# A change to a kernel

A Trainium2 kernel in raw Bass. Each change is traced through the code before it is run; then its result is given, and at the end why.

## The inputs

From the reference program:

~~~python
kernel_name = 'mk_seq_postln_d1_jaxref_r8_d9f477'
~~~

The reference program's inputs, by name, type and shape:

~~~text
L0_attn_u: float32 [4, 1024, 256]
L0_attn_W_in: float32 [1288, 256]
L0_attn_conv_w: float32 [768, 1, 4]
L0_attn_conv_b: float32 [768]
L0_attn_dt_bias: float32 [8]
L0_attn_A_log: float32 [8]
L0_attn_D: float32 [8]
L0_attn_norm_w: float32 [512]
L0_attn_W_out: float32 [256, 512]
L0_ffn_gate_w: float32 [16, 256]
L0_ffn_sgate_w: float32 [1, 256]
L0_ffn_w13: float32 [16, 352, 256]
L0_ffn_w2: float32 [16, 256, 176]
L0_ffn_shared_gate_up_w: float32 [1408, 256]
L0_ffn_shared_down_w: float32 [256, 704]
~~~

## The kernel

This version passes the check below. Parts that the changes do not touch are left out, as marked.

~~~python
from contextlib import ExitStack
import concourse.bass as bass
from concourse import mybir
F32 = mybir.dt.float32
I32 = mybir.dt.int32
U32 = mybir.dt.uint32
ALU = mybir.AluOpType
ACT = mybir.ActivationFunctionType
AX = mybir.AxisListType
P = 128
DM = 256
KD = DM // P
DI = 512
KI = DI // P
NS = 128
NH = 8
HD = DI // NH
CONV = DI + 2 * NS
NG = CONV // P
GB, GC = KI, KI + 1
TAPS = 4
HALO = TAPS - 1
PROJ = 2 * DI + 2 * NS + NH
BATCH, SEQ = 4, 1024
CH = SEQ // P
NC = BATCH * CH
BLK = 512
QB = BLK // P
NE = 16
TOPK = 4
FI = 176
HF = FI // 2
NSL = 704 // FI
REGION = NC * P + P
TILES = NC * TOPK + NE
RING = 4
YROW = DM + 2 * TOPK
ODD = YROW + 1
XW = ODD + 1
EPS = 1e-5
RANK = DM
TOT = RANK + NE
START = 1
def met(count):
    return START + count
def primed(count):
    return 16 + count
def prime(pool, kept, sems):
    for j, s in enumerate(sems):
        pool.dma_start(kept.spare[j:j + 1, :], kept.padrow[0:1, 0:1]).then_inc(s, 16)
def start(nc, sems):
    with nc.Block() as block:
        @block.sync
        def _(sp):
            for s in sems:
                sp.sem_inc(s, START)
class Steps:
    def __init__(self, eng, sem, base=0):
        self.eng, self.sem, self.base, self.n = eng, sem, base, 0
    def done(self, ins, apart=False):
        self.n += 1
        ins.then_inc(self.sem, 1)
        self.eng.wait_ge(self.sem, self.base + self.n)
        if apart:
            waits_end(self.eng)
def waits_end(eng):
    eng.nop(nofuse=True)
class Kept:
    def __init__(self, x_rows, y_rows, base, spare, ident, ones, half, padrow, iota_e, reg0, place, w13, banks):
        self.x_rows, self.y_rows, self.base, self.spare = x_rows, y_rows, base, spare
        self.ident, self.ones, self.half, self.padrow, self.iota_e = ident, ones, half, padrow, iota_e
        self.reg0, self.place, self.w13, self.banks = reg0, place, w13, banks
def bc(ap, where, shape):
    return ap.unsqueeze(where).to_broadcast(shape)
def build(nc, uT, u, w_in, conv_w, conv_b, dt_bias, a_log, d_skip, norm_w, w_out, gate, up, down, out):
    with ExitStack() as whole:
        def keep(name, shape, dt=F32):
            return whole.enter_context(nc.sbuf_tensor(name, shape, dt))
        kept = Kept(
            x_rows=nc.dram_tensor("x_rows", (NE * REGION + P, XW), F32, kind="Internal").ap(),
            y_rows=nc.dram_tensor("y_rows", (NC * P * TOPK + 2 * P, DM), F32, kind="Internal").ap(),
            base=nc.dram_tensor("base", (NC * P, DM), F32, kind="Internal").ap(),
            spare=nc.dram_tensor("spare", (2, 1), F32, kind="Internal").ap(),
            ident=keep("ident", [P, P]),
            ones=keep("ones", [P, P]),
            half=keep("half", [P, 1]),
            padrow=keep("padrow", [P, XW]),
            iota_e=keep("iota_e", [P, NE]),
            reg0=keep("reg0", [P, NE]),
            place=keep("place", [P, NE]),
            w13=keep("w13", [P, NE * KD * 2 * FI]),
            banks=[whole.enter_context(nc.psum_tensor(f"bank{i}", [P, 512], F32)) for i in range(8)],
        )
        mamba(nc, kept, uT, u, w_in, conv_w, conv_b, dt_bias, a_log, d_skip, norm_w, w_out, gate, up, down)
        experts(nc, kept, down)
        combine(nc, kept, out)
def mamba(nc, kept, uT, u, w_in, conv_w, conv_b, dt_bias, a_log, d_skip, norm_w, w_out, gate, up, down):
    ident, ones, half, place = kept.ident, kept.ones, kept.half, kept.place
    PA, PX, PG, PD, PY, PO = kept.banks[0:2], kept.banks[2], kept.banks[3], kept.banks[4:6], kept.banks[6], kept.banks[7]
    with ExitStack() as ctx:
        def sb(name, shape, dt=F32):
            return ctx.enter_context(nc.sbuf_tensor(name, shape, dt))
        looped = []
        def sem(name):
            looped.append(once(name))
            return looped[-1]
        def once(name):
            return ctx.enter_context(nc.semaphore(name))
# ... lines 109 to 121 left out
        before = sb("before", [P, P])
# ... lines 123 to 135 left out
        E = sb("E", [P, NH, P])
        M = sb("M", [P, NH, P])
# ... lines 138 to 178 left out
        hT = sb("hT", [HF, 2, 2, P])
        loaded = once("loaded")
        consts = once("consts")
        setup = once("setup")
        uT_in = [sem("uT_in0"), sem("uT_in1")]
        u_in = [sem("u_in0"), sem("u_in1")]
        scattered = [once("scattered0"), once("scattered1")]
        acc_out = [sem("acc_out0"), sem("acc_out1")]
        w13_in = once("w13_in")
        padded = once("padded_end")
        pa_made = sem("pa_made")
        raw_in = sem("raw_in")
# ... lines 191 to 239 left out
        hT_ready = sem("hT_ready")
# ... lines 241 to 244 left out
        LOADS = 14
        CONSTS = 11
        DVE_BASE = 1 + 15 + NG * (TAPS - 1)
        DVE_TURN = 15 + 2 * NG * (TAPS - 1) + CH * (11 + 3) + CH + CH - 1
        POOL_BASE = 5
        POOL_TURN = CH + CH - 1
        def at(c, w=P):
            return slice(c * w, c * w + w)
        def heads(ap):
            return ap.rearrange("p (h d) -> p h d", h=NH)
        def over(ap):
            return bc(ap, 2, [P, NH, HD])
# ... lines 257 to 269 left out
        PA_TURN = len(plans[True])
        assert PA_TURN % 2 == 0 and NG % 2 == 0 and CH - QB == NG - 2
        kinds = {"raw": (raw_in, NG, 2 * NG), "up": (h_ready, 0, CH * NSL)}
        def bank_of(key, more):
            return PA[plans[more].index(key) % 2]
# ... lines 275 to 283 left out
        def turns(eng, turn):
            with eng.Fori(0, BATCH - 1) as b:
                turn(b, True)
            turn(BATCH - 1, False)
        start(nc, looped)
        with nc.Block() as block:
            @block.sync
            def _(sp):
                for t, src in ((win, w_in), (cw, conv_w), (cb, conv_b), (dtb, dt_bias), (ah, a_log),
                               (dsk, d_skip), (nw, norm_w), (wout, w_out), (gw, gate), (sdn, down[:, NE:])):
                    sp.dma_start(t[:], src).then_inc(loaded, 16)
                for s in range(NSL):
                    sp.dma_start(sup[:, s], up[:, NE + s]).then_inc(loaded, 16)
                for k in range(2):
                    sp.dma_start(uTb[:, k], uT[:, :, k * BLK:(k + 1) * BLK]).then_inc(uT_in[k], 16)
                def turn(b, more):
                    for c in range(CH + 1):
                        if c < CH:
                            sp.wait_ge(res_ready, met(b * CH + max(c - 1, 0)))
                            sp.dma_start(ut[:, c % 2], u[bass.ds(b * SEQ + c * P, P), :]).then_inc(u_in[c % 2], 16)
                        if more and c in (QB - 1, CH - 1):
                            k = c // QB
                            sp.wait_ge(z_made, met(b * CH + c + 1))
                            sp.dma_start(uTb[:, k], uT[:, :, bass.ds((b + 1) * SEQ + k * BLK, BLK)]).then_inc(uT_in[k], 16)
                        if c:
                            sp.wait_ge(acc_ready, met(b * CH + c))
                            sp.dma_start(kept.base[bass.ds(b * SEQ + (c - 1) * P, P), :],
                                         acc[:, (c - 1) % 2]).then_inc(acc_out[(c - 1) % 2], 16)
                    part = NE // BATCH * KD * 2 * FI
                    sp.dma_start(kept.w13[:, bass.ds(b * part, part)],
                                 up[:, bass.ds(b * (NE // BATCH), NE // BATCH)].rearrange("p e k n -> p (e k n)")).then_inc(w13_in, 16)
                sp.wait_ge(consts, CONSTS)
                turns(sp, turn)
                sp.dma_start(kept.x_rows[NE * REGION:NE * REGION + P, :], kept.padrow[:]).then_inc(padded, 16)
                for j in range(2):
                    sp.wait_ge(acc_out[j], met(NC // 2 * 16))
                sp.wait_ge(padded, 16)
                sp.wait_ge(w13_in, BATCH * 16)
            @block.gpsimd
            def _(pool):
                pool.memset(ident[:], 0.0).then_inc(pool_own, 1)
                pool.memset(incl[:], 1.0).then_inc(pool_own, 1)
                pool.memset(later[:], 1.0).then_inc(pool_own, 1)
                pool.memset(before[:], 1.0).then_inc(pool_own, 1)
                pool.memset(ones[:], 1.0).then_inc(consts, 1)
                pool.memset(half[:], -0.5).then_inc(consts, 1)
                pool.memset(kept.padrow[:], 0.0).then_inc(pool_own, 1)
                pool.iota(kept.iota_e[:], [[1, NE]], base=0, channel_multiplier=0,
                          allow_small_or_imprecise_dtypes=True).then_inc(consts, 1)
                pool.iota(tok_p[:], [[0, 1]], base=0, channel_multiplier=1,
                          allow_small_or_imprecise_dtypes=True).then_inc(consts, 1)
                pool.wait_ge(pool_own, POOL_BASE)
                pool.memset(kept.padrow[:, ODD:XW], float(P)).then_inc(consts, 1)
                pool.memset(kept.padrow[:, DM + TOPK:DM + 2 * TOPK], -1.0).then_inc(consts, 1)
                pool.iota(kept.padrow[:, YROW:ODD], [[0, 1]], base=NC * P * TOPK, channel_multiplier=1,
                          allow_small_or_imprecise_dtypes=True).then_inc(consts, 1)
                pool.affine_select(out=ident[:], in_=ident[:], compare_op=ALU.not_equal, fill=1.0, base=0,
                                   pattern=[[-1, P]], channel_multiplier=1).then_inc(consts, 1)
                pool.affine_select(out=incl[:], in_=incl[:], compare_op=ALU.is_ge, fill=0.0, base=0,
                                   pattern=[[1, P]], channel_multiplier=-1).then_inc(consts, 1)
                pool.affine_select(out=later[:], in_=later[:], compare_op=ALU.is_ge, fill=0.0, base=-1,
                                   pattern=[[-1, P]], channel_multiplier=1).then_inc(consts, 1)
                pool.affine_select(out=before[:], in_=before[:], compare_op=ALU.is_ge, fill=0.0, base=-1,
                                   pattern=[[1, P]], channel_multiplier=-1).then_inc(consts, 1)
                pool.wait_ge(consts, CONSTS)
                pool.wait_ge(loaded, 16 * LOADS)
                prime(pool, kept, scattered)
                def spread(b, c):
                    pool.wait_ge(dA_ready, met(b + 1))
                    pool.wait_ge(diff_made, met((b * CH + c) * 2))
                    pool.tensor_tensor(dAw[:], bc(incl[:], 1, [P, NH, P]),
                                       bc(dA[:, at(c, NH)], 2, [P, NH, P]), ALU.mult).then_inc(dAw_ready, 1)
                def turn(b, more):
                    own = Steps(pool, pool_own, POOL_BASE + b * POOL_TURN)
                    for c in range(CH + 1):
# ... lines 359 to 376 left out
                        if c:
                            pool.wait_ge(slot_ready, met(b * CH + c))
                            waits_end(pool)
                            for j in range(TOPK):
                                pool.indirect_dma_start(
                                    kept.x_rows,
                                    bass.IndirectOffsetOnAxis(ap=sloti[:, (c - 1) % 2, j:j + 1].bitcast(U32), axis=0),
                                    x1[:, (c - 1) % 2], None).then_inc(scattered[(c - 1) % 2], 16)
                        if c < CH:
                            pool.wait_ge(ss_ready, met(b * CH + c + 1))
# ... lines 387 to 400 left out
                def project(bank, k, g):
                    for d in range(KD):
                        mm = pe.matmul(bank[:], win[:, d, at(NG - 2 + g)], uTb[:, k, d, :], start=d == 0, stop=d == KD - 1)
                    mm.then_inc(pa_made, 1)
# ... lines 405 to 559 left out
                def conv_silu(b, k, g):
                    act.wait_ge(conv_made, met((b * 2 + k) * NG + g + 1))
                    act.activation(xc[:, k, g], xc[:, k, g], ACT.Silu).then_inc(xc_ready, 1)
                def dt_exponent(b):
                    act.wait_ge(dt_abs, met(b + 1))
                    act.activation(dtw[:, 2], dtw[:, 1], ACT.Exp).then_inc(dt_exp, 1)
                def decays(b):
                    act.wait_ge(sums_made, met(b + 1))
                    act.activation(dec[:].rearrange("p a n -> p (a n)"), PX[:, CH * NH:4 * CH * NH], ACT.Exp).then_inc(dec_ready, 1)
                def turn(b, more):
                    def made(key):
                        return NG + b * PA_TURN + plans[more].index(key) + 1
                    def raw_turn(k, g):
                        key = ("raw", k, g)
                        raw_copy(bank_of(key, more), b + 1 - k, k, g, made(key))
# ... lines 575 to 658 left out
            def _(dve):
# ... lines 660 to 710 left out
                def weigh_inputs(b):
                    dve.wait_ge(dec_ready, met(b + 1))
                    dve.wait_ge(xs_ready, met(b * CH))
                    dve.tensor_tensor(din[:], dec[:, 1], dts[:], ALU.mult).then_inc(din_ready, 1)
                def turn(b, more):
# ... lines 716 to 747 left out
                        dve.tensor_tensor(hb[:, s % 2], gs[:, s % 2], bank_of(("up", c, s), more)[:, FI:2 * FI],
                                          ALU.mult).then_inc(h_ready, 1)
                    for c in range(CH + 1):
# ... lines 751 to 809 left out
                        if c < CH:
# ... lines 811 to 817 left out
                            own.done(dve.bn_aggr(mv[:], bst[:]))
                            dve.tensor_scalar(vare[:], mv[:, 1:2], EPS, None, ALU.add).then_inc(var_ready, 1)
                            dve.wait_ge(std_ready, met(n + 1))
                            dve.wait_ge(scattered[c % 2], primed((b * (CH // 2) + c // 2) * 16 * TOPK))
                            dve.tensor_scalar(x1[:, c % 2, 0:DM], res[:], mv[:, 0:1], rstd[:], ALU.subtract,
                                              ALU.mult).then_inc(x1_ready, 1)
# ... lines 824 to 840 left out
                turns(dve, turn)
                dve.wait_ge(scattered[0], primed(NC // 2 * TOPK * 16))
                dve.wait_ge(scattered[1], primed(NC // 2 * TOPK * 16))
def experts(nc, kept, down):
    pX, pU, pH, pO = (kept.banks[2 * j:2 * j + 2] for j in range(4))
    w13 = kept.w13
    with ExitStack() as ctx:
        def sb(name, shape, dt=F32):
            return ctx.enter_context(nc.sbuf_tensor(name, shape, dt))
        def sem(name):
            return ctx.enter_context(nc.semaphore(name))
        w2 = sb("w2", [HF, NE * 2 * DM])
        free = sb("free", [P, NE], I32)
        cnt = sb("cnt", [P, NE])
        cnti = sb("cnti", [P, NE], I32)
# ... lines 856 to 858 left out
        jump = sb("jump", [P, NE])
        tile_no = sb("tile_no", [P, TILES])
        past = sb("past", [P, TILES, NE])
        pastj = sb("pastj", [P, TILES, NE])
        expert = sb("expert", [P, TILES])
        jumped = sb("jumped", [P, TILES])
        row = sb("row", [P, TILES])
        table = sb("table", [P, 3, TILES], I32)
# ... lines 867 to 869 left out
        pair = sb("pair", [P, RING, 2, TOPK])
        chosen = sb("chosen", [P, RING, 2])
        y_row = sb("y_row", [P, RING], I32)
        xT = sb("xT", [P, 2, KD, P])
        gs = sb("gse", [P, 2, FI])
        hb = sb("hbe", [P, 2, FI])
        hT = sb("hTe", [HF, 2, 2, P])
        yo = sb("yo", [P, 2, DM])
        w2_in = sem("w2_in")
        nums = sem("nums")
        own_sem = sem("layout_own")
        free_ready = sem("free_ready")
        padded = sem("padded")
        table_ready = sem("table_ready")
        x_in = [sem(f"x_in{j}") for j in range(RING)]
        picked = sem("picked")
        xT_made = sem("xT_made_e")
        xT_ready = sem("xT_ready_e")
        u_made = sem("u_made")
        gs_ready = sem("gs_ready_e")
        h_ready = sem("h_ready_e")
        hT_made = sem("hT_made_e")
        hT_ready = sem("hT_ready_e")
        d_made = sem("d_made")
        yo_ready = sem("yo_ready")
        scattered = [sem("scattered0_e"), sem("scattered1_e")]
        LAYOUT = 10
        def pad(eng, experts_of):
            eng.wait_ge(free_ready, 1)
            for e in experts_of:
                at_row = eng.value_load(free[0:1, e:e + 1], min_val=0, max_val=NE * REGION - P)
                eng.dma_start(kept.x_rows[bass.ds(at_row, P), :], kept.padrow[:]).then_inc(padded, 16)
        def turns(eng, step):
            for k in range(RING):
                step(k, k, 0, True)
            with eng.Fori(1, TILES // RING) as i:
                for k in range(RING):
                    step(RING * i + k, k, i, False)
        with nc.Block() as block:
            @block.sync
            def _(sp):
                for e in range(0, NE, 4):
                    sp.dma_start(w2[:, e * 2 * DM:(e + 4) * 2 * DM],
                                 down[:, e:e + 4].rearrange("p e k n -> p (e k n)")).then_inc(w2_in, 16)
                pad(sp, range(0, NE, 2))
                sp.wait_ge(table_ready, 3)
                sp.wait_ge(padded, NE * 16)
                def load(t, k, turn, first):
                    at_row = sp.value_load(table[0:1, 2, bass.ds(t, 1)], min_val=0, max_val=NE * REGION)
                    if not first:
                        sp.wait_ge(xT_made, t - RING + 1)
                        sp.wait_ge(picked, t - RING + 1)
                    sp.dma_start(xr[:, k], kept.x_rows[bass.ds(at_row, P), :]).then_inc(x_in[k], 16)
                turns(sp, load)
            @block.gpsimd
            def _(pool):
                pool.iota(tile_no[:], [[1, TILES]], base=0, channel_multiplier=0,
                          allow_small_or_imprecise_dtypes=True).then_inc(nums, 1)
                pool.memset(ones_e[:], 1.0).then_inc(nums, 1)
                pool.iota(nth[:], [[1, TOPK]], base=0, channel_multiplier=0,
                          allow_small_or_imprecise_dtypes=True).then_inc(nums, 1)
                prime(pool, kept, scattered)
                def scatter(t, k, turn, first):
                    pool.wait_ge(yo_ready, t + 1)
                    waits_end(pool)
                    pool.indirect_dma_start(
                        kept.y_rows, bass.IndirectOffsetOnAxis(ap=y_row[:, k:k + 1].bitcast(U32), axis=0),
                        yo[:, k % 2], None).then_inc(scattered[k % 2], 16)
                turns(pool, scatter)
                pool.wait_ge(scattered[0], primed(TILES // 2 * 16))
                pool.wait_ge(scattered[1], primed(TILES // 2 * 16))
            @block.tensor
            def _(pe):
                pe.wait_ge(table_ready, 3)
                pe.wait_ge(w2_in, NE // 4 * 16)
                def up_column(t):
                    return pe.value_load(table[0:1, 0, bass.ds(t, 1)], min_val=0, max_val=(NE - 1) * KD * 2 * FI)
                def down_column(t):
                    return pe.value_load(table[0:1, 1, bass.ds(t, 1)], min_val=0, max_val=(NE - 1) * 2 * DM)
                def turn_rows(t, k, turn):
                    pe.wait_ge(x_in[k], turn * 16 + 16)
                    for d in range(KD):
                        mm = pe.transpose(pX[k % 2][:, d * P:(d + 1) * P], xr[:, k, d * P:(d + 1) * P], kept.ident[:])
                    mm.then_inc(xT_made, 1)
                def go_up(t, k, column):
                    pe.wait_ge(xT_ready, t + 1)
                    for d in range(KD):
                        mm = pe.matmul(pU[k % 2][:, 0:2 * FI], xT[:, k % 2, d],
                                       w13[:, bass.ds(column + d * 2 * FI, 2 * FI)], start=d == 0, stop=d == KD - 1)
                    mm.then_inc(u_made, 1)
                def turn_hidden(t, k):
                    pe.wait_ge(h_ready, t + 1)
                    for j in range(2):
                        mm = pe.transpose(pH[k % 2][0:HF, j * P:(j + 1) * P], hb[:, k % 2, j * HF:(j + 1) * HF], kept.ident[:])
                    mm.then_inc(hT_made, 1)
                def go_down(t, k, column, first=False):
                    pe.wait_ge(hT_ready, t + 1)
                    if not first:
                        pe.wait_ge(yo_ready, t - 1)
                    for j in range(2):
                        mm = pe.matmul(pO[k % 2][:, 0:DM], hT[:, k % 2, j], w2[:, bass.ds(column + j * DM, DM)],
                                       start=j == 0, stop=j == 1)
                    mm.then_inc(d_made, 1)
                turn_rows(0, 0, 0)
                for k in range(RING):
                    if k >= 2:
                        go_down(k - 2, k - 2, down_column(k - 2), first=True)
                    if k >= 1:
                        turn_hidden(k - 1, k - 1)
                    go_up(k, k, up_column(k))
                    turn_rows(k + 1, (k + 1) % RING, (k + 1) // RING)
                def four(turn, last):
                    down_at = down_column(RING * turn - 2)
                    for k in range(RING):
                        t = RING * turn + k
                        go_down(t - 2, (k - 2) % RING, down_at)
                        up_at = up_column(t)
                        turn_hidden(t - 1, (k - 1) % RING)
                        go_up(t, k, up_at)
                        if k < RING - 1:
                            down_at = down_column(t - 1)
                        if not (last and k == RING - 1):
                            turn_rows(t + 1, (k + 1) % RING, turn + (k + 1) // RING)
                with pe.Fori(1, TILES // RING - 1) as turn:
                    four(turn, False)
                four(TILES // RING - 1, True)
                go_down(TILES - 2, 2, down_column(TILES - 2))
                turn_hidden(TILES - 1, 3)
                go_down(TILES - 1, 3, down_column(TILES - 1))
            @block.scalar
            def _(act):
                def copy_rows(t, k):
                    act.wait_ge(xT_made, t + 1)
                    act.copy(xT[:, k % 2].rearrange("p k t -> p (k t)"), pX[k % 2][:, 0:DM]).then_inc(xT_ready, 1)
                def copy_hidden(t, k, first=False):
                    act.wait_ge(hT_made, t + 1)
                    if not first:
                        act.wait_ge(d_made, t - 1)
                    act.copy(hT[:, k % 2].rearrange("p k t -> p (k t)"), pH[k % 2][0:HF, 0:2 * P]).then_inc(hT_ready, 1)
                def gate(t, k):
                    act.wait_ge(u_made, t + 1)
                    act.activation(gs[:, k % 2], pU[k % 2][:, 0:FI], ACT.Silu).then_inc(gs_ready, 1)
                pad(act, range(1, NE, 2))
                copy_rows(0, 0)
                for k in range(RING):
                    if k >= 1:
                        copy_hidden(k - 1, k - 1, first=k < 3)
                    gate(k, k)
                    copy_rows(k + 1, (k + 1) % RING)
                def four(turn, last):
                    for k in range(RING):
                        t = RING * turn + k
                        copy_hidden(t - 1, (k - 1) % RING)
                        gate(t, k)
                        if not (last and k == RING - 1):
                            copy_rows(t + 1, (k + 1) % RING)
                with act.Fori(1, TILES // RING - 1) as turn:
                    four(turn, False)
                four(TILES // RING - 1, True)
                copy_hidden(TILES - 1, 3)
            @block.vector
            def _(dve):
                own = Steps(dve, own_sem)
                dve.wait_ge(nums, 3)
                dve.tensor_copy(free[:], kept.place[:]).then_inc(free_ready, 1)
                own.done(dve.tensor_tensor(cnt[:], kept.place[:], kept.reg0[:], ALU.subtract))
                own.done(dve.tensor_scalar(cnti[:], cnt[:], float(P - 1), None, ALU.add))
                own.done(dve.tensor_scalar(cnti[:], cnti[:], 7, None, ALU.arith_shift_right))
                own.done(dve.tensor_copy(tiles[:], cnti[:]))
                own.done(dve.tensor_tensor_scan(ends[:], ones_e[:], tiles[:], 0.0, ALU.mult, ALU.add))
                own.done(dve.tensor_scalar(jump[:], tiles[:], -float(P), float(REGION), ALU.mult, ALU.add))
                own.done(dve.tensor_tensor(past[:], bc(tile_no[:], 2, [P, TILES, NE]), bc(ends[:], 1, [P, TILES, NE]), ALU.is_ge))
                own.done(dve.tensor_tensor(pastj[:], past[:], bc(jump[:], 1, [P, TILES, NE]), ALU.mult))
                dve.tensor_reduce(expert[:], past[:], AX.X, ALU.add)
                own.done(dve.tensor_reduce(jumped[:], pastj[:], AX.X, ALU.add))
                own.done(dve.scalar_tensor_tensor(row[:], tile_no[:], float(P), jumped[:], ALU.mult, ALU.add))
                for j, width in enumerate((KD * 2 * FI, 2 * DM)):
                    dve.tensor_scalar(table[:, j], expert[:], float(NE - 1), float(width), ALU.min, ALU.mult).then_inc(table_ready, 1)
                dve.tensor_scalar(table[:, 2], row[:], float(NE * REGION), None, ALU.min).then_inc(table_ready, 1)
                assert own.n == LAYOUT, own.n
                def pick(t, k, turn, n):
                    dve.wait_ge(x_in[k], turn * 16 + 16)
                    dve.tensor_tensor(hit[:, k], xr[:, k, DM + TOPK:DM + 2 * TOPK],
                                      expert[:, bass.ds(t, 1)].to_broadcast([P, TOPK]), ALU.is_equal).then_inc(own_sem, 1)
                    dve.wait_ge(own_sem, n + 1)
                    dve.tensor_tensor(pair[:, k, 0], hit[:, k], xr[:, k, DM:DM + TOPK], ALU.mult)
                    dve.tensor_tensor(pair[:, k, 1], hit[:, k], nth[:], ALU.mult).then_inc(own_sem, 1)
                    dve.wait_ge(own_sem, n + 2)
                    dve.tensor_reduce(chosen[:, k], pair[:, k], AX.X, ALU.add).then_inc(own_sem, 1)
                def place_row(k):
                    if k % 2 == 0:
                        dve.tensor_tensor(y_row[:, k:k + 1], xr[:, k, YROW:ODD], chosen[:, k, 1:2], ALU.add).then_inc(picked, 1)
                    else:
                        dve.scalar_tensor_tensor(y_row[:, k:k + 1], xr[:, k, YROW:ODD], chosen[:, k, 1:2], xr[:, k, ODD:XW],
                                                 ALU.add, ALU.add).then_inc(picked, 1)
                def emit(t, k, n, before=None):
                    dve.wait_ge(own_sem, n)
                    dve.wait_ge(d_made, t + 1)
                    if before is not None:
                        dve.wait_ge(scattered[k % 2], primed(before * 16))
                    dve.tensor_scalar(yo[:, k % 2], pO[k % 2][:, 0:DM], chosen[:, k, 0:1], None,
                                      ALU.mult).then_inc(yo_ready, 1)
                def hide(t, k):
                    dve.wait_ge(gs_ready, t + 1)
                    dve.tensor_tensor(hb[:, k % 2], gs[:, k % 2], pU[k % 2][:, FI:2 * FI], ALU.mult).then_inc(h_ready, 1)
                for k in range(RING):
                    hide(k, k)
                    if k >= 2:
                        emit(k - 2, k - 2, LAYOUT + 3 * (k - 1))
                    pick(k, k, 0, LAYOUT + 3 * k)
                    dve.wait_ge(own_sem, LAYOUT + 3 * (k + 1))
                    place_row(k)
                with dve.Fori(1, TILES // RING) as turn:
                    for k in range(RING):
                        t = RING * turn + k
                        hide(t, k)
                        emit(t - 2, (k - 2) % RING, LAYOUT + 3 * (t - 1), 2 * turn - 1 + k // 2)
                        pick(t, k, turn, LAYOUT + 3 * t)
                        dve.wait_ge(own_sem, LAYOUT + 3 * (t + 1))
                        place_row(k)
                for k in (2, 3):
                    t = TILES - RING + k
                    emit(t, k, LAYOUT + 3 * (t + 1), TILES // 2 - 1)
def combine(nc, kept, out):
    TB = 4
    NB = NC // TB
    with ExitStack() as ctx:
        def sb(name, shape, dt=F32):
            return ctx.enter_context(nc.sbuf_tensor(name, shape, dt))
        def sem(name):
            return ctx.enter_context(nc.semaphore(name))
        IN = 3
# ... lines 1102 to 1121 left out
        def block_rows(t, i, each):
            n = TB * P * each
            return t[i * n:(i + 1) * n, :].rearrange("(p j) d -> p j d", p=P)
        with nc.Block() as block:
            @block.sync
            def _(sp):
                for i in range(NB):
                    if i >= IN:
                        sp.wait_ge(sum_ready, i - IN + 1)
                    sp.dma_start(ys[:, i % IN].rearrange("p t k d -> p (t k) d"),
                                 block_rows(kept.y_rows, i, TOPK)).then_inc(ys_in[i % IN], 16)
                    sp.dma_start(xb[:, i % IN], block_rows(kept.base, i, 1)).then_inc(xb_in[i % IN], 16)
                for j in range(2):
                    sp.wait_ge(written[j], NB // 2 * 16)
            @block.vector
            def _(dve):
                def add_four(i):
                    y = ys[:, i % IN]
                    dve.wait_ge(ys_in[i % IN], (i // IN + 1) * 16)
                    dve.tensor_tensor(y[:, :, 0:2], y[:, :, 0:2], y[:, :, 2:4], ALU.add).then_inc(pairs_ready, 1)
                    dve.wait_ge(pairs_ready, i + 1)
                    dve.tensor_tensor(y[:, :, 0], y[:, :, 0], y[:, :, 1], ALU.add).then_inc(four_ready, 1)
                def stats(i):
                    dve.wait_ge(sum_ready, i + 1)
                    for j in range(TB):
                        s = dve.bn_stats(bst[:, i % 2, j], sm[:, i % 2, j])
                    s.then_inc(stats_ready, 1)
                    dve.wait_ge(stats_ready, 2 * i + 1)
                    for j in range(TB):
                        s = dve.bn_aggr(mv[:, i % 2, j], bst[:, i % 2, j])
                    s.then_inc(stats_ready, 1)
                    dve.wait_ge(stats_ready, 2 * i + 2)
                    dve.tensor_scalar(vare[:, i % 2], mv[:, i % 2, :, 1], EPS, None, ALU.add).then_inc(var_ready, 1)
                def finish(i):
                    dve.wait_ge(std_ready, i + 1)
                    if i >= 2:
                        dve.wait_ge(res_ready, i - 1)
                    dve.scalar_tensor_tensor(shift[:, i % 2], mv[:, i % 2, :, 0], -1.0, rstd[:, i % 2], ALU.mult,
                                             ALU.mult).then_inc(shift_ready, 1)
                for i in range(NB):
                    add_four(i)
                    if i:
                        stats(i - 1)
                        finish(i - 1)
                stats(NB - 1)
                finish(NB - 1)
            @block.gpsimd
            def _(pool):
                for i in range(NB):
                    pool.wait_ge(four_ready, i + 1)
                    pool.wait_ge(xb_in[i % IN], (i // IN + 1) * 16)
                    if i >= 2:
                        pool.wait_ge(res_ready, i - 1)
                    pool.tensor_tensor(sm[:, i % 2], ys[:, i % IN, :, 0], xb[:, i % IN], ALU.add).then_inc(sum_ready, 1)
                    pool.wait_ge(var_ready, i + 1)
                    pool.tensor_tensor(rstd[:, i % 2], vare[:, i % 2], kept.half[:].to_broadcast([P, TB]),
                                       ALU.pow).then_inc(std_ready, 1)
            @block.scalar
            def _(act):
                for i in range(NB):
                    act.wait_ge(shift_ready, i + 1)
                    if i >= 2:
                        act.wait_ge(written[i % 2], i // 2 * 16)
                    for j in range(TB):
                        r = act.activation(res[:, i % 2, j], sm[:, i % 2, j], ACT.Identity, bias=shift[:, i % 2, j:j + 1],
                                           scale=rstd[:, i % 2, j:j + 1])
                    r.then_inc(res_ready, 1)
                    act.wait_ge(res_ready, i + 1)
                    act.dma_start(block_rows(out, i, 1), res[:, i % 2]).then_inc(written[i % 2], 16)
def kernel(**inputs):
# ... lines 1192 to 1195 left out
    def halves(w, p):
        return w.T.reshape(w.shape[1] // p, p, w.shape[0]).transpose(1, 0, 2)
# ... lines 1198 to 1220 left out
    args = [nc.dram_tensor(k, v.shape, F32, kind="ExternalInput").ap() for k, v in arrays.items()]
    out = nc.dram_tensor("out_dram", (tokens, DM), F32, kind="ExternalOutput").ap()
# ... lines 1223 to 1226 left out
~~~

## The check

Each version is built for the chip and then run in the instruction-level simulator with its race detector on. The run must end, and the outputs must be finite and agree with the reference within bounds. A version can fail by a data race, a semaphore race, a deadlock, NaN or inf, wrong values, a read of memory that it has not written, or a refusal by the build. The simulator fills memory that was never written with NaN and refuses most reads of bytes that still belong to an earlier tile.

## Change 1, to the kernel above

~~~diff
--- before.py
+++ after.py
@@ -2,6 +2,7 @@
 import concourse.bass as bass
 from concourse import mybir
 F32 = mybir.dt.float32
+F32R = mybir.dt.float32r
 I32 = mybir.dt.int32
 U32 = mybir.dt.uint32
 ALU = mybir.AluOpType
@@ -66,10 +67,10 @@
 def waits_end(eng):
     eng.nop(nofuse=True)
 class Kept:
-    def __init__(self, x_rows, y_rows, base, spare, ident, ones, half, padrow, iota_e, reg0, place, w13, banks):
+    def __init__(self, x_rows, y_rows, base, spare, ident, ones, half, padrow, iota_e, reg0, place, banks):
         self.x_rows, self.y_rows, self.base, self.spare = x_rows, y_rows, base, spare
         self.ident, self.ones, self.half, self.padrow, self.iota_e = ident, ones, half, padrow, iota_e
-        self.reg0, self.place, self.w13, self.banks = reg0, place, w13, banks
+        self.reg0, self.place, self.banks = reg0, place, banks
 def bc(ap, where, shape):
     return ap.unsqueeze(where).to_broadcast(shape)
 def build(nc, uT, u, w_in, conv_w, conv_b, dt_bias, a_log, d_skip, norm_w, w_out, gate, up, down, out):
@@ -88,11 +89,10 @@
             iota_e=keep("iota_e", [P, NE]),
             reg0=keep("reg0", [P, NE]),
             place=keep("place", [P, NE]),
-            w13=keep("w13", [P, NE * KD * 2 * FI]),
             banks=[whole.enter_context(nc.psum_tensor(f"bank{i}", [P, 512], F32)) for i in range(8)],
         )
         mamba(nc, kept, uT, u, w_in, conv_w, conv_b, dt_bias, a_log, d_skip, norm_w, w_out, gate, up, down)
-        experts(nc, kept, down)
+        experts(nc, kept, up, down)
         combine(nc, kept, out)
 def mamba(nc, kept, uT, u, w_in, conv_w, conv_b, dt_bias, a_log, d_skip, norm_w, w_out, gate, up, down):
     ident, ones, half, place = kept.ident, kept.ones, kept.half, kept.place
@@ -184,7 +184,6 @@
         u_in = [sem("u_in0"), sem("u_in1")]
         scattered = [once("scattered0"), once("scattered1")]
         acc_out = [sem("acc_out0"), sem("acc_out1")]
-        w13_in = once("w13_in")
         padded = once("padded_end")
         pa_made = sem("pa_made")
         raw_in = sem("raw_in")
@@ -309,16 +308,11 @@
                             sp.wait_ge(acc_ready, met(b * CH + c))
                             sp.dma_start(kept.base[bass.ds(b * SEQ + (c - 1) * P, P), :],
                                          acc[:, (c - 1) % 2]).then_inc(acc_out[(c - 1) % 2], 16)
-                    part = NE // BATCH * KD * 2 * FI
-                    sp.dma_start(kept.w13[:, bass.ds(b * part, part)],
-                                 up[:, bass.ds(b * (NE // BATCH), NE // BATCH)].rearrange("p e k n -> p (e k n)")).then_inc(w13_in, 16)
-                sp.wait_ge(consts, CONSTS)
                 turns(sp, turn)
                 sp.dma_start(kept.x_rows[NE * REGION:NE * REGION + P, :], kept.padrow[:]).then_inc(padded, 16)
                 for j in range(2):
                     sp.wait_ge(acc_out[j], met(NC // 2 * 16))
                 sp.wait_ge(padded, 16)
-                sp.wait_ge(w13_in, BATCH * 16)
             @block.gpsimd
             def _(pool):
                 pool.memset(ident[:], 0.0).then_inc(pool_own, 1)
@@ -841,15 +835,19 @@
                 turns(dve, turn)
                 dve.wait_ge(scattered[0], primed(NC // 2 * TOPK * 16))
                 dve.wait_ge(scattered[1], primed(NC // 2 * TOPK * 16))
-def experts(nc, kept, down):
+def experts(nc, kept, up, down):
     pX, pU, pH, pO = (kept.banks[2 * j:2 * j + 2] for j in range(4))
-    w13 = kept.w13
     with ExitStack() as ctx:
         def sb(name, shape, dt=F32):
             return ctx.enter_context(nc.sbuf_tensor(name, shape, dt))
         def sem(name):
             return ctx.enter_context(nc.semaphore(name))
-        w2 = sb("w2", [HF, NE * 2 * DM])
+        UP, DOWN = KD * 2 * FI, 2 * DM
+        STAGE = 4
+        w13 = sb("w13", [P, 2, NE * UP], F32R)
+        w2 = sb("w2", [HF, 2, NE * DOWN], F32R)
+        raw13 = sb("raw13", [P, STAGE, UP])
+        raw2 = sb("raw2", [HF, STAGE, DOWN])
         free = sb("free", [P, NE], I32)
         cnt = sb("cnt", [P, NE])
         cnti = sb("cnti", [P, NE], I32)
@@ -859,7 +857,6 @@
         jump = sb("jump", [P, NE])
         tile_no = sb("tile_no", [P, TILES])
         past = sb("past", [P, TILES, NE])
-        pastj = sb("pastj", [P, TILES, NE])
         expert = sb("expert", [P, TILES])
         jumped = sb("jumped", [P, TILES])
         row = sb("row", [P, TILES])
@@ -870,12 +867,16 @@
         pair = sb("pair", [P, RING, 2, TOPK])
         chosen = sb("chosen", [P, RING, 2])
         y_row = sb("y_row", [P, RING], I32)
-        xT = sb("xT", [P, 2, KD, P])
+        xT = sb("xT", [P, 2, 2, KD * P], F32R)
         gs = sb("gse", [P, 2, FI])
         hb = sb("hbe", [P, 2, FI])
-        hT = sb("hTe", [HF, 2, 2, P])
+        hT = sb("hTe", [HF, 2, 2, 2 * P], F32R)
         yo = sb("yo", [P, 2, DM])
-        w2_in = sem("w2_in")
+        raw_in = [sem(f"raw_in{j}") for j in range(STAGE)]
+        hi13_ready = sem("hi13_ready")
+        hi2_ready = sem("hi2_ready")
+        lo13_ready = sem("lo13_ready")
+        lo2_ready = sem("lo2_ready")
         nums = sem("nums")
         own_sem = sem("layout_own")
         free_ready = sem("free_ready")
@@ -884,16 +885,18 @@
         x_in = [sem(f"x_in{j}") for j in range(RING)]
         picked = sem("picked")
         xT_made = sem("xT_made_e")
-        xT_ready = sem("xT_ready_e")
+        xhi_ready = sem("xhi_ready")
+        xlo_ready = sem("xlo_ready")
         u_made = sem("u_made")
         gs_ready = sem("gs_ready_e")
         h_ready = sem("h_ready_e")
         hT_made = sem("hT_made_e")
-        hT_ready = sem("hT_ready_e")
+        hhi_ready = sem("hhi_ready")
+        hlo_ready = sem("hlo_ready")
         d_made = sem("d_made")
         yo_ready = sem("yo_ready")
         scattered = [sem("scattered0_e"), sem("scattered1_e")]
-        LAYOUT = 10
+        LAYOUT = 11
         def pad(eng, experts_of):
             eng.wait_ge(free_ready, 1)
             for e in experts_of:
@@ -908,10 +911,14 @@
         with nc.Block() as block:
             @block.sync
             def _(sp):
-                for e in range(0, NE, 4):
-                    sp.dma_start(w2[:, e * 2 * DM:(e + 4) * 2 * DM],
-                                 down[:, e:e + 4].rearrange("p e k n -> p (e k n)")).then_inc(w2_in, 16)
-                pad(sp, range(0, NE, 2))
+                for e in range(NE):
+                    if e == STAGE:
+                        pad(sp, range(0, NE, 2))
+                    if e >= STAGE:
+                        sp.wait_ge(lo13_ready, e - STAGE + 1)
+                        sp.wait_ge(lo2_ready, e - STAGE + 1)
+                    sp.dma_start(raw13[:, e % STAGE], up[:, e].rearrange("p k n -> p (k n)")).then_inc(raw_in[e % STAGE], 16)
+                    sp.dma_start(raw2[:, e % STAGE], down[:, e].rearrange("p k n -> p (k n)")).then_inc(raw_in[e % STAGE], 16)
                 sp.wait_ge(table_ready, 3)
                 sp.wait_ge(padded, NE * 16)
                 def load(t, k, turn, first):
@@ -929,6 +936,11 @@
                 pool.iota(nth[:], [[1, TOPK]], base=0, channel_multiplier=0,
                           allow_small_or_imprecise_dtypes=True).then_inc(nums, 1)
                 prime(pool, kept, scattered)
+                for e in range(NE):
+                    pool.wait_ge(raw_in[e % STAGE], (e // STAGE + 1) * 32)
+                    pool.wait_ge(hi2_ready, e + 1)
+                    pool.tensor_tensor(w2[:, 1, e * DOWN:(e + 1) * DOWN], raw2[:, e % STAGE],
+                                       w2[:, 0, e * DOWN:(e + 1) * DOWN], ALU.subtract).then_inc(lo2_ready, 1)
                 def scatter(t, k, turn, first):
                     pool.wait_ge(yo_ready, t + 1)
                     waits_end(pool)
@@ -941,35 +953,39 @@
             @block.tensor
             def _(pe):
                 pe.wait_ge(table_ready, 3)
-                pe.wait_ge(w2_in, NE // 4 * 16)
+                pe.wait_ge(lo13_ready, NE)
+                pe.wait_ge(lo2_ready, NE)
                 def up_column(t):
-                    return pe.value_load(table[0:1, 0, bass.ds(t, 1)], min_val=0, max_val=(NE - 1) * KD * 2 * FI)
+                    return pe.value_load(table[0:1, 0, bass.ds(t, 1)], min_val=0, max_val=(NE - 1) * UP)
                 def down_column(t):
-                    return pe.value_load(table[0:1, 1, bass.ds(t, 1)], min_val=0, max_val=(NE - 1) * 2 * DM)
+                    return pe.value_load(table[0:1, 1, bass.ds(t, 1)], min_val=0, max_val=(NE - 1) * DOWN)
+                def product(out, x, w, at_col, width, lo_ready, t):
+                    def term(j, a, b, **flags):
+                        return pe.matmul(out, x[:, a, j * P:(j + 1) * P], w[:, b, bass.ds(at_col + j * width, width)], **flags)
+                    for j in range(2):
+                        term(j, 0, 0, start=j == 0, stop=False)
+                        term(j, 0, 1, start=False, stop=False)
+                    pe.wait_ge(lo_ready, t + 1)
+                    term(0, 1, 0, start=False, stop=False)
+                    return term(1, 1, 0, start=False, stop=True)
                 def turn_rows(t, k, turn):
                     pe.wait_ge(x_in[k], turn * 16 + 16)
                     for d in range(KD):
                         mm = pe.transpose(pX[k % 2][:, d * P:(d + 1) * P], xr[:, k, d * P:(d + 1) * P], kept.ident[:])
                     mm.then_inc(xT_made, 1)
                 def go_up(t, k, column):
-                    pe.wait_ge(xT_ready, t + 1)
-                    for d in range(KD):
-                        mm = pe.matmul(pU[k % 2][:, 0:2 * FI], xT[:, k % 2, d],
-                                       w13[:, bass.ds(column + d * 2 * FI, 2 * FI)], start=d == 0, stop=d == KD - 1)
-                    mm.then_inc(u_made, 1)
+                    pe.wait_ge(xhi_ready, t + 1)
+                    product(pU[k % 2][:, 0:2 * FI], xT[:, k % 2], w13, column, 2 * FI, xlo_ready, t).then_inc(u_made, 1)
                 def turn_hidden(t, k):
                     pe.wait_ge(h_ready, t + 1)
                     for j in range(2):
                         mm = pe.transpose(pH[k % 2][0:HF, j * P:(j + 1) * P], hb[:, k % 2, j * HF:(j + 1) * HF], kept.ident[:])
                     mm.then_inc(hT_made, 1)
                 def go_down(t, k, column, first=False):
-                    pe.wait_ge(hT_ready, t + 1)
+                    pe.wait_ge(hhi_ready, t + 1)
                     if not first:
                         pe.wait_ge(yo_ready, t - 1)
-                    for j in range(2):
-                        mm = pe.matmul(pO[k % 2][:, 0:DM], hT[:, k % 2, j], w2[:, bass.ds(column + j * DM, DM)],
-                                       start=j == 0, stop=j == 1)
-                    mm.then_inc(d_made, 1)
+                    product(pO[k % 2][:, 0:DM], hT[:, k % 2], w2, column, DM, hlo_ready, t).then_inc(d_made, 1)
                 turn_rows(0, 0, 0)
                 for k in range(RING):
                     if k >= 2:
@@ -1000,18 +1016,31 @@
             def _(act):
                 def copy_rows(t, k):
                     act.wait_ge(xT_made, t + 1)
-                    act.copy(xT[:, k % 2].rearrange("p k t -> p (k t)"), pX[k % 2][:, 0:DM]).then_inc(xT_ready, 1)
+                    act.copy(xT[:, k % 2, 0], pX[k % 2][:, 0:DM]).then_inc(xhi_ready, 1)
                 def copy_hidden(t, k, first=False):
                     act.wait_ge(hT_made, t + 1)
                     if not first:
                         act.wait_ge(d_made, t - 1)
-                    act.copy(hT[:, k % 2].rearrange("p k t -> p (k t)"), pH[k % 2][0:HF, 0:2 * P]).then_inc(hT_ready, 1)
+                    act.copy(hT[:, k % 2, 0], pH[k % 2][0:HF, 0:2 * P]).then_inc(hhi_ready, 1)
                 def gate(t, k):
                     act.wait_ge(u_made, t + 1)
                     act.activation(gs[:, k % 2], pU[k % 2][:, 0:FI], ACT.Silu).then_inc(gs_ready, 1)
-                pad(act, range(1, NE, 2))
+                def emit(t, k, before=None):
+                    act.wait_ge(picked, t + 1)
+                    act.wait_ge(d_made, t + 1)
+                    if before is not None:
+                        act.wait_ge(scattered[k % 2], primed(before * 16))
+                    act.activation(yo[:, k % 2], pO[k % 2][:, 0:DM], ACT.Copy, scale=chosen[:, k, 0:1]).then_inc(yo_ready, 1)
+                for e in range(NE):
+                    act.wait_ge(raw_in[e % STAGE], (e // STAGE + 1) * 32)
+                    act.copy(w13[:, 0, e * UP:(e + 1) * UP], raw13[:, e % STAGE]).then_inc(hi13_ready, 1)
+                    act.copy(w2[:, 0, e * DOWN:(e + 1) * DOWN], raw2[:, e % STAGE]).then_inc(hi2_ready, 1)
+                    if e == STAGE - 1:
+                        pad(act, range(1, NE, 2))
                 copy_rows(0, 0)
                 for k in range(RING):
+                    if k >= 2:
+                        emit(k - 2, k - 2)
                     if k >= 1:
                         copy_hidden(k - 1, k - 1, first=k < 3)
                     gate(k, k)
@@ -1019,6 +1048,7 @@
                 def four(turn, last):
                     for k in range(RING):
                         t = RING * turn + k
+                        emit(t - 2, (k - 2) % RING, 2 * turn - 1 + k // 2)
                         copy_hidden(t - 1, (k - 1) % RING)
                         gate(t, k)
                         if not (last and k == RING - 1):
@@ -1026,27 +1056,44 @@
                 with act.Fori(1, TILES // RING - 1) as turn:
                     four(turn, False)
                 four(TILES // RING - 1, True)
+                emit(TILES - 2, 2, TILES // 2 - 1)
                 copy_hidden(TILES - 1, 3)
+                emit(TILES - 1, 3, TILES // 2 - 1)
             @block.vector
             def _(dve):
                 own = Steps(dve, own_sem)
                 dve.wait_ge(nums, 3)
                 dve.tensor_copy(free[:], kept.place[:]).then_inc(free_ready, 1)
+                def lo_weights(experts_of):
+                    for e in experts_of:
+                        dve.wait_ge(raw_in[e % STAGE], (e // STAGE + 1) * 32)
+                        dve.wait_ge(hi13_ready, e + 1)
+                        dve.tensor_tensor(w13[:, 1, e * UP:(e + 1) * UP], raw13[:, e % STAGE], w13[:, 0, e * UP:(e + 1) * UP],
+                                          ALU.subtract).then_inc(lo13_ready, 1)
                 own.done(dve.tensor_tensor(cnt[:], kept.place[:], kept.reg0[:], ALU.subtract))
                 own.done(dve.tensor_scalar(cnti[:], cnt[:], float(P - 1), None, ALU.add))
                 own.done(dve.tensor_scalar(cnti[:], cnti[:], 7, None, ALU.arith_shift_right))
                 own.done(dve.tensor_copy(tiles[:], cnti[:]))
                 own.done(dve.tensor_tensor_scan(ends[:], ones_e[:], tiles[:], 0.0, ALU.mult, ALU.add))
                 own.done(dve.tensor_scalar(jump[:], tiles[:], -float(P), float(REGION), ALU.mult, ALU.add))
+                lo_weights(range(0, STAGE))
                 own.done(dve.tensor_tensor(past[:], bc(tile_no[:], 2, [P, TILES, NE]), bc(ends[:], 1, [P, TILES, NE]), ALU.is_ge))
-                own.done(dve.tensor_tensor(pastj[:], past[:], bc(jump[:], 1, [P, TILES, NE]), ALU.mult))
-                dve.tensor_reduce(expert[:], past[:], AX.X, ALU.add)
-                own.done(dve.tensor_reduce(jumped[:], pastj[:], AX.X, ALU.add))
+                own.done(dve.tensor_reduce(expert[:], past[:], AX.X, ALU.add))
+                own.done(dve.tensor_tensor(past[:], past[:], bc(jump[:], 1, [P, TILES, NE]), ALU.mult))
+                lo_weights(range(STAGE, 2 * STAGE))
+                own.done(dve.tensor_reduce(jumped[:], past[:], AX.X, ALU.add))
                 own.done(dve.scalar_tensor_tensor(row[:], tile_no[:], float(P), jumped[:], ALU.mult, ALU.add))
-                for j, width in enumerate((KD * 2 * FI, 2 * DM)):
+                for j, width in enumerate((UP, DOWN)):
                     dve.tensor_scalar(table[:, j], expert[:], float(NE - 1), float(width), ALU.min, ALU.mult).then_inc(table_ready, 1)
                 dve.tensor_scalar(table[:, 2], row[:], float(NE * REGION), None, ALU.min).then_inc(table_ready, 1)
                 assert own.n == LAYOUT, own.n
+                lo_weights(range(2 * STAGE, NE))
+                def lo_rows(t, k):
+                    dve.wait_ge(xhi_ready, t + 1)
+                    dve.tensor_tensor(xT[:, k % 2, 1], pX[k % 2][:, 0:DM], xT[:, k % 2, 0], ALU.subtract).then_inc(xlo_ready, 1)
+                def lo_hidden(t, k):
+                    dve.wait_ge(hhi_ready, t + 1)
+                    dve.tensor_tensor(hT[:, k % 2, 1], pH[k % 2][0:HF, 0:2 * P], hT[:, k % 2, 0], ALU.subtract).then_inc(hlo_ready, 1)
                 def pick(t, k, turn, n):
                     dve.wait_ge(x_in[k], turn * 16 + 16)
                     dve.tensor_tensor(hit[:, k], xr[:, k, DM + TOPK:DM + 2 * TOPK],
@@ -1056,40 +1103,34 @@
                     dve.tensor_tensor(pair[:, k, 1], hit[:, k], nth[:], ALU.mult).then_inc(own_sem, 1)
                     dve.wait_ge(own_sem, n + 2)
                     dve.tensor_reduce(chosen[:, k], pair[:, k], AX.X, ALU.add).then_inc(own_sem, 1)
-                def place_row(k):
+                    dve.wait_ge(own_sem, n + 3)
                     if k % 2 == 0:
                         dve.tensor_tensor(y_row[:, k:k + 1], xr[:, k, YROW:ODD], chosen[:, k, 1:2], ALU.add).then_inc(picked, 1)
                     else:
                         dve.scalar_tensor_tensor(y_row[:, k:k + 1], xr[:, k, YROW:ODD], chosen[:, k, 1:2], xr[:, k, ODD:XW],
                                                  ALU.add, ALU.add).then_inc(picked, 1)
-                def emit(t, k, n, before=None):
-                    dve.wait_ge(own_sem, n)
-                    dve.wait_ge(d_made, t + 1)
-                    if before is not None:
-                        dve.wait_ge(scattered[k % 2], primed(before * 16))
-                    dve.tensor_scalar(yo[:, k % 2], pO[k % 2][:, 0:DM], chosen[:, k, 0:1], None,
-                                      ALU.mult).then_inc(yo_ready, 1)
                 def hide(t, k):
                     dve.wait_ge(gs_ready, t + 1)
                     dve.tensor_tensor(hb[:, k % 2], gs[:, k % 2], pU[k % 2][:, FI:2 * FI], ALU.mult).then_inc(h_ready, 1)
+                lo_rows(0, 0)
                 for k in range(RING):
+                    if k >= 1:
+                        lo_hidden(k - 1, k - 1)
                     hide(k, k)
-                    if k >= 2:
-                        emit(k - 2, k - 2, LAYOUT + 3 * (k - 1))
+                    lo_rows(k + 1, (k + 1) % RING)
                     pick(k, k, 0, LAYOUT + 3 * k)
-                    dve.wait_ge(own_sem, LAYOUT + 3 * (k + 1))
-                    place_row(k)
-                with dve.Fori(1, TILES // RING) as turn:
+                def four(turn, last):
                     for k in range(RING):
                         t = RING * turn + k
+                        lo_hidden(t - 1, (k - 1) % RING)
                         hide(t, k)
-                        emit(t - 2, (k - 2) % RING, LAYOUT + 3 * (t - 1), 2 * turn - 1 + k // 2)
+                        if not (last and k == RING - 1):
+                            lo_rows(t + 1, (k + 1) % RING)
                         pick(t, k, turn, LAYOUT + 3 * t)
-                        dve.wait_ge(own_sem, LAYOUT + 3 * (t + 1))
-                        place_row(k)
-                for k in (2, 3):
-                    t = TILES - RING + k
-                    emit(t, k, LAYOUT + 3 * (t + 1), TILES // 2 - 1)
+                with dve.Fori(1, TILES // RING - 1) as turn:
+                    four(turn, False)
+                four(TILES // RING - 1, True)
+                lo_hidden(TILES - 1, 3)
 def combine(nc, kept, out):
     TB = 4
     NB = NC // TB
~~~

### Trace

1. Hunks in diff order.
 - `F32R` is added. `Kept` loses `w13`, and `experts` gains `up`.
 - mamba loses `w13_in`, its four loads and its end wait. SP also loses `sp.wait_ge(consts, CONSTS)`.
 - New SBUF tensors are `w13` [128,2,11264] and `w2` [88,2,8192] in F32R, plus `raw13` and `raw2` with 4 stages. `pastj` goes. `xT` and `hT` gain a hi/lo axis and become F32R.
 - New semaphores are `raw_in0..3`, `hi13/hi2/lo13/lo2_ready`, `xhi/xlo_ready` and `hhi/hlo_ready`. `LAYOUT` becomes 11.
 - SP streams raw weights. ACT makes the hi parts, DVE makes lo13 and Pool makes lo2.
 - PE gets `product`, with six matmuls per tile half. `emit` moves from DVE to ACT. DVE gains `lo_weights`, `lo_rows` and `lo_hidden`, and `place_row` is folded into `pick`.

2. Does SBUF hold it? Bytes per partition:
 - w13 90112, w2 65536, raw13 11264, raw2 8192: 175104.
 - past 144·16·4 = 9216, giving 184320.
 - xr, as its uses imply, 4·266·4 = 4256; xT 4096; hT 4096: 196768.
 - gs and hb 2816, yo 2048, table 1728: 203360.
 - tile_no, expert, jumped and row 2304: 205664.
 - Seven [P,16] tensors 448, small ones 256: 206368.
 - Kept: 512+512+4+1064+192 = 2284: 208652.
 The Trainium skill gives about 208 KiB usable, which is 212992. About 4340 bytes remain, more than small padding of some forty tensors. Some declarations are left out, but their uses fix the shapes. In mamba the kernel shrinks by 45056.

3. Is `padrow` safe without SP's `consts` wait? In mamba SP's only reader is the DMA after `turns(sp, turn)`. By then SP has passed `acc_ready` at met(32). Pool writes padrow, then executes `pool.wait_ge(consts, CONSTS)`, and only afterwards issues `dAw` with `dAw_ready`. The lines from there to acc are partly left out. The printed ones show `sums_made`, `dec_ready` and `din_ready` on the way, and x1 awaiting `std_ready`. Acc of the last chunk cannot come before the decays. The order appears to be carried through semaphores, so no fault is shown here.

4. Is `raw_in[j]` ambiguous with two DMAs per stage? Waits are for 32·(r+1), so both full increments are needed. Stage 0 is reloaded at e=4 after lo13_ready ≥ 1 and lo2_ready ≥ 1. lo13 follows hi13, and lo2 follows hi2, so ACT, DVE and Pool have all passed their waits of 32 and finished reading before the count moves toward 64. For e=15, 12 of each are needed; the same rule holds.

5. Can the staging deadlock? SP loads e=0..3, then `pad` waits on free_ready, which DVE gives after `nums`. DVE reaches `lo_weights(0..3)` after six layout steps, and ACT has made hi 0..3 before its own `pad`. Pool does lo2. SP then gets its counts at e=4. DVE's 4..7 wait on raw loads that need only lo 1..4; 8..15 follow the table writes. SP waits for `table_ready` only after its last load, which needs lo 12, while DVE has written the table before lo 8. No cycle.

6. The layout count: cnt, cnti, shift, tiles, ends, jump make 6; past 7; expert 8; past in place 9; jumped 10; row 11. The assert holds. `expert` is finished before past is overwritten because `own.done` waits on it.

7. PE: `lo13_ready` and `lo2_ready` at 16 imply the hi halves, since each lo waits for its hi. The largest column is 15·704, and 10560+352+352 = 11264 ends exactly at the tensor. Down: 15·512+512 = 8192. Outputs are 352 and 256 fp32, within one bank. Only the first of six matmuls has start, so the other five accumulate in the same columns. All operands are F32R written by engines as F32R; stationary and moving agree in partitions, 128 and 88.

8. pX: DVE now reads it too. `lo_rows(t)` waits for `xhi_ready`, so ACT's read of that bank has ended. `turn_rows(t+1)` follows `go_up(t)`, which waited for xlo t+1, so tile t−1's readers of that bank are done. xT slot reuse: copy_rows(t+1) waits for xT_made t+2, issued after go_up(t−1), and the skill states matmuls complete in program order. DVE's lo write follows xhi.

9. pH and hT: turn_hidden(t−1) rewrites the bank of tile t−3, whose lo_hidden ended before the last two matmuls of go_down(t−3), which wait for hlo. copy_hidden(t) waits for d_made t−1, covering go_down(t−2). lo_hidden(t) follows hhi t+1, and so inherits that wait. pU still has gate before hide, and go_up(t) after h_ready t.

10. pO and `emit` on ACT: go_down(t) waits for yo_ready t−1, so emit(t−2) has read. Counts for the yo slot: turn 1, k=0, tile 2 gives before=1 (tile 0). k=2, tile 4 gives 2 (tiles 0 and 2). Tile 142 gets 71 (tiles 0..140). All match the prime of 16.

11. Does DVE lose the wait that protected `y_row`? The old DVE emit(t−2) waited on the scatter of t−4 before pick(t). Now ACT emit(t−2) does this, and gate(t) is later on ACT. pick(t) follows hide(t), which waits for gs_ready t+1, so scatter t−4 is still before the rewrite. `chosen[:, k]` is read by emit(t−4): go_down(t−2) waits for yo_ready t−3, go_up(t) is behind it, then u_made, gate and gs_ready. It is covered by semaphores.

12. Main loop cycles, t=4: ACT emit(2) needs picked 3 and d_made 3; PE go_down(2) needs hhi 3, hlo 3, yo_ready 1. DVE made lo_hidden(2) at k=3 before hide(3). turn_hidden(3) needs hide(3), made at k=3. DVE lo_hidden(3) then waits for copy_hidden(3), which follows emit(2). go_up(4) needs lo_rows(4), made at k=3. At k=2 of the prologue emit(0) needs pick(0) and lo_hidden(0), both before DVE's k=2 step. x loads need picked t−3, far behind. The last turn skips rows 144; the tail go_down(142), turn_hidden(143), copy_hidden(143), lo_hidden(143), go_down(143), emit(143) is acyclic.

13. Legality: Pool touches SBUF only; DVE takes one PSUM input and one SBUF input. ACT `Copy` with a [P,1] scale matches ACTIVATE's per-partition scale operand. `raw13` and `raw2` DMAs do not cast.

14. Values: hi·hi + hi·lo + lo·hi drops only lo·lo, while the routing is computed in mamba by unchanged lines. Error should stay small.

15. The riskiest new access is the `y_row` rewrite with `emit` on another engine; `dve.wait_ge(gs_ready, t + 1)` closes it. Residual doubt lies in the tight SBUF total, the F32R operand rules of the builder, and the unprinted chain behind the removed `consts` wait. The forecast is a pass.

Verdict before the run: it passes the check (chance of passing: 77 in 100).

### Result

The version passed the check.

## Why change 1 passed

A near version deadlocked:

~~~text
DeadlockException: Deadlock detected!
simulate(): machine quiescent with 19 timeline(s) still parked — deadlock:
  core 0 I-6882: parked on SemWait { wait: SyncWait { sync_type: semaphore, id: 174, ant_name: Some("lo13_ready"), wait_mode: sem_ge_imm, wait_value: Some(5), wait_reg: None }, receive_overhead_ns: 0 }
  core 0 I-7095: parked on SemWait { wait: SyncWait { sync_type: semaphore, id: 173, ant_name: Some("hi2_ready"), wait_mode: sem_ge_imm, wait_value: Some(5), wait_reg: None }, receive_overhead_ns: 35 }
[cut]
~~~

From that version to this one:

~~~diff
--- before.py
+++ after.py
@@ -1037,5 +1037,6 @@
                     act.copy(w2[:, 0, e * DOWN:(e + 1) * DOWN], raw2[:, e % STAGE]).then_inc(hi2_ready, 1)
                     if e == STAGE - 1:
-                        copy_rows(0, 0)
+                        pad(act, range(1, NE, 2))
+                copy_rows(0, 0)
                 for k in range(RING):
                     if k >= 2:
~~~

The riskiest place is the weight staging on ACT, because PE transposes nothing until `pe.wait_ge(lo13_ready, NE)` and `pe.wait_ge(lo2_ready, NE)` hold, 16 each. Every lo part needs its hi part from ACT, so ACT must issue all 16 pairs of copies before it waits on anything from PE. The passing version does this. At `e == STAGE - 1` it runs only `pad(act, range(1, NE, 2))`, which needs `free_ready`, DVE's first output after `nums`. `copy_rows(0, 0)`, with its `act.wait_ge(xT_made, t + 1)`, stands after the loop.

The near version put `copy_rows(0, 0)` at that point inside the loop. ACT then stops after hi 0..3 and waits for `xT_made` 1. PE cannot give it: by the code PE is still at `pe.wait_ge(table_ready, 3)`, ahead of its waits for 16 lo parts, because DVE stops in `lo_weights(range(STAGE, 2 * STAGE))` for `hi13_ready` 5, before the table writes. The message fits. `hi2_ready` 5 is Pool's wait at e=4. `lo13_ready` 5 is SP's wait at e=8 (8-4+1), after it loaded 0..7. ACT's own parked wait is not among the printed lines, so it is inferred from the code.

The line `pad(act, range(1, NE, 2))` also supplies 8 of the 16 increments behind `sp.wait_ge(padded, NE * 16)`. With SP's even experts alone the count would end at 128 of 256, a second block likely behind the first (not run separately). The rule comes from the code's waits and in-order issue.

The trace in hindsight. The forecast was right. Step 5 decides it: it follows SP, DVE, Pool and ACT's `pad` through the staging and finds "No cycle". It leaves out the edge that the near version breaks: PE's waits for the table and for 16 lo parts, against the place of `copy_rows(0, 0)` after the loop. Step 7 quotes those PE counts but only as protection of the weights, and the 8+8 split behind `padded` is not counted. Step 3 rests on left-out lines for the order from `consts` to acc. Step 2 infers the undeclared shapes from their uses. The pass settles for the checker the doubts about space, the F32R operands and the removed `consts` wait; for the chip it settles nothing.

To carry over. When a change makes one engine prepare all the weights that another engine waits for in full, check that no wait on that second engine's output stands inside the preparing loop, and that every share of a split count such as `padded` is still issued.
